# A change to a kernel

A Trainium2 kernel in raw Bass. Each change is traced through the code before it is run; then its result is given, and at the end why.

## The inputs

From the reference program:

~~~python
kernel_name = 'mk_conv_seq_d1_conv_nchw256_r4_849ad8'
_drawn_inputs = setup_inputs
def setup_inputs(seed: int=0):
    np.random.seed(seed)
    _w = jnp.asarray
    def _rec_inputs():
        import jax
        import jax.numpy as jnp
        _gk = jax.random.key(seed)
        x = -0.0003957 + 1 * jax.random.normal(jax.random.fold_in(_gk, 1), (16, 64, 56, 56), jnp.float32)
        return x
    x = _rec_inputs()
    def _L0_conv_setup():
        import jax, jax.numpy as jnp
        import numpy as np
        EPS = 1e-05
        CG_GROUPS = 4
        CG_ALPHA = 2.0
        def conv3x3(x, w, stride=1):
            return jax.lax.conv_general_dilated(x, w, window_strides=(stride, stride), padding=((1, 1), (1, 1)), dimension_numbers=('NCHW', 'OIHW', 'NCHW'))
        def qconv_cg(x, w, theta):
            cin = x.shape[1]
            base = cin // CG_GROUPS
            yp = conv3x3(x[:, :base], w[:, :base])
            yr = conv3x3(x[:, base:], w[:, base:])
            d = jax.nn.sigmoid(CG_ALPHA * (yp - theta[None, :, None, None]))
            return yp + d * yr
        def bn(x, gamma, beta, mean, var):
            inv = gamma * jax.lax.rsqrt(var + EPS)
            return x * inv[None, :, None, None] + (beta - mean * inv)[None, :, None, None]
        key = jax.random.key(seed)
        k0, k1, k2 = jax.random.split(key, 3)
        C = 64
        x = jax.random.normal(k0, (16, C, 56, 56), jnp.float32)
        scale = 1.0 / np.sqrt(C * 9)
        w_a = jax.random.normal(k1, (C, C, 3, 3), jnp.float32) * scale
        w_b = jax.random.normal(k2, (C, C, 3, 3), jnp.float32) * scale
        z = jnp.zeros((C,), jnp.float32)
        o = jnp.ones((C,), jnp.float32)
        return dict(x=x, w_a=w_a, theta_a=z, gamma_a=o, beta_a=z, mean_a=z, var_a=o, w_b=w_b, theta_b=z, gamma_b=o, beta_b=z, mean_b=z, var_b=o)
    _L0_conv_all = _L0_conv_setup()
    _L0_conv_in = {k: v for k, v in _L0_conv_all.items() if k in ('w_a', 'theta_a', 'gamma_a', 'beta_a', 'mean_a', 'var_a', 'w_b', 'theta_b', 'gamma_b', 'beta_b', 'mean_b', 'var_b')}
    del _L0_conv_all
    return {'x': x, 'L0_conv_w_a': _L0_conv_in['w_a'], 'L0_conv_theta_a': _L0_conv_in['theta_a'], 'L0_conv_gamma_a': _L0_conv_in['gamma_a'], 'L0_conv_beta_a': _L0_conv_in['beta_a'], 'L0_conv_mean_a': _L0_conv_in['mean_a'], 'L0_conv_var_a': _L0_conv_in['var_a'], 'L0_conv_w_b': _L0_conv_in['w_b'], 'L0_conv_theta_b': _L0_conv_in['theta_b'], 'L0_conv_gamma_b': _L0_conv_in['gamma_b'], 'L0_conv_beta_b': _L0_conv_in['beta_b'], 'L0_conv_mean_b': _L0_conv_in['mean_b'], 'L0_conv_var_b': _L0_conv_in['var_b']}
def setup_inputs(seed=0):
    import zlib
    import numpy as np
    out = dict(_drawn_inputs(seed))
    spreads = {'L0_conv_theta_a': (0.0, 0.428),
     'L0_conv_gamma_a': (1.0, 0.2),
     'L0_conv_beta_a': (0.0, 0.1),
     'L0_conv_mean_a': (0.0, 0.1),
     'L0_conv_var_a': (1.0, 0.2),
     'L0_conv_theta_b': (0.0, 0.352),
     'L0_conv_gamma_b': (1.0, 0.2),
     'L0_conv_beta_b': (0.0, 0.1),
     'L0_conv_mean_b': (0.0, 0.1),
     'L0_conv_var_b': (1.0, 0.2)}
    factors = {}
    for name, (base, spread) in spreads.items():
        noise = np.random.default_rng([zlib.crc32(name.encode()), seed]).standard_normal(out[name].shape)
        drawn = base * np.exp(spread * noise) if base else spread * noise
        out[name] = jnp.asarray(drawn.astype(out[name].dtype))
    for name, factor in factors.items():
        out[name] = (out[name] * factor).astype(out[name].dtype)
    return out
~~~

## The kernel

This version passes the check below.

~~~python
from contextlib import ExitStack
import concourse.bass as bass
from concourse import mybir
ALU = mybir.AluOpType
ACT = mybir.ActivationFunctionType
F32 = mybir.dt.float32
F32R = mybir.dt.float32r
P = 128
EPS = 1e-5
ALPHA = 2.0
GROUPS = 4
TAPS = 3
BANK = 512
GR = 16
ROWS = 2 * GR
BLK, BLK_B = 8, 9
SHORT, SHORT_PAIRS = 7, 2
YR_BANKS, YP_BANKS = 5, 3
TURNS = ((0, 1, 2, 3), (0, 3, 2, 1), (1, 0, 3, 2), (2, 1, 0, 3))
ROUND = len(TURNS)
OFFSET = (2, 0, 6, 12)
EARLY = 3
WARM = 7
W_BANK, W_STEPS = 4, (40, 50)
XH_IMGS, X_IMGS, H_IMGS, MIX, Z_RING, OUT_RING = 4, 5, 4, 4, 4, 4
MARGIN = 8
SOON = 4
def gated_conv_pair_kernel(nc, x, w_a, theta_a, gamma_a, beta_a, mean_a, var_a,
                           w_b, theta_b, gamma_b, beta_b, mean_b, var_b, out):
    B, C, H, W = x.shape
    assert C == GROUPS * GR and GROUPS * ROWS == P and B % 2 == 0
    SLOTS = H // 2
    XS = SLOTS + 1
    PITCH = W + 1
    HALF = BLK // 2
    HRING = H_IMGS * SLOTS
    EDGE = BLK
    assert BLK_B * PITCH - 1 <= BANK and SLOTS == 3 * BLK + HALF == 3 * BLK_B + 1 and B % EDGE == 0
    a_slots = []
    for pair in range(B // 2):
        size = SHORT if pair < SHORT_PAIRS else BLK
        for img in (2 * pair, 2 * pair + 1):
            a_slots += [[(img, t, size)] for t in range(0, SLOTS - size + 1, size)]
        if SLOTS % size:
            assert SLOTS % size == HALF
            a_slots.append([(2 * pair, SLOTS - HALF, HALF), (2 * pair + 1, SLOTS - HALF, HALF)])
    NA = len(a_slots)
    a_of = {(img, t): n for n, parts in enumerate(a_slots) for img, first, k in parts
            for t in range(first, first + k)}
    NB, NE = 3 * B, B // EDGE
    second = []
    for img in range(B):
        second += [("b", 3 * img + r) for r in range(3)]
        if img == EDGE:
            second.append(("e", 0))
    second[-4:] = [second[-3], second[-2], second[-4], second[-1], ("e", 1)]
    def b_slots(n):
        return n // 3, 1 + n % 3 * BLK_B, BLK_B
    def a_needed(blk):
        kind, n = blk
        if kind == "e":
            return a_of[(n + 1) * EDGE - 1, SLOTS - 1] + 1
        img, s0, k = b_slots(n)
        return max(a_of[img, t] for t in range(s0 - 1, s0 + k)) + 1
    order, place = [], {}
    for n in range(NA + len(second)):
        na = sum(kind == "a" for kind, m in order)
        nb = len(order) - na
        ready = nb < len(second) and na >= a_needed(second[nb]) and place["a", a_needed(second[nb]) - 1] + MARGIN <= n
        blk = second[nb] if na == NA or ready and order[-1][0] == "a" else ("a", na)
        place[blk] = n
        order.append(blk)
    TOTAL = len(order)
    assert TOTAL % ROUND == 0
    AHEAD = sum(kind == "a" for kind, n in order[:2 * ROUND])
    def turn(g, b):
        return TURNS[g].index(b % ROUND)
    def visited(g, visit):
        return visit // ROUND * ROUND + TURNS[g][visit % ROUND]
    def visits(g, b):
        return b // ROUND * ROUND + turn(g, b) + 1
    def bank_groups(b):
        return sorted(range(1, GROUPS), key=lambda g: turn(g, b) * 18 + OFFSET[g])
    def group_before(g, b):
        if g == 0 or g == bank_groups(b)[0]:
            return None
        return bank_groups(b)[bank_groups(b).index(g) - 1]
    def slots_of(blk):
        kind, n = blk
        return BLK_B if kind == "b" else EDGE if kind == "e" else sum(k for img, t, k in a_slots[n])
    def leading(blk):
        return 1 - slots_of(blk) % 2
    second_of = {blk: n for n, blk in enumerate(second)}
    def residual_done(img):
        return second_of["b", 3 * img + 2] + 1
    IN_BANK = (TOTAL - 3, TOTAL - 2)
    BY_TWO = len(second) - 2
    edge_sources = [n for n, parts in enumerate(a_slots) if parts[0][1] == 0 or parts[0][1] + parts[0][2] == SLOTS]
    chunks = []
    for parts in a_slots:
        img, t, k = parts[0]
        last = XS if t + k + HALF >= SLOTS else t + k + 1
        chunks.append((img, t + 1 if t else 0, last) if len(parts) == 1 else None)
    def chunks_needed(n):
        return sum(c is not None for c in chunks[:n + 1])
    with ExitStack() as ctx:
        def sb(name, shape, dt=F32):
            return ctx.enter_context(nc.sbuf_tensor(name, shape, dt))
        def sem(name):
            return ctx.enter_context(nc.semaphore(name))
        x32 = sb("x32", [P, X_IMGS * XS, W])
        x_hi = sb("x_hi", [P, XH_IMGS, 1 + XS * PITCH + 1], F32R)
        x_lo = sb("x_lo", [P, XH_IMGS, 1 + XS * PITCH + 1], F32R)
        h_hi = sb("h_hi", [P, 1 + HRING * PITCH + 1], F32R)
        h_lo = sb("h_lo", [P, 1 + HRING * PITCH + 1], F32R)
        mix = sb("mix", [P, MIX, BLK_B * W])
        z = sb("z", [P, Z_RING, BLK * W])
        rows_out = sb("rows_out", [P, OUT_RING, BLK_B * W])
        EDGE_COLS = 1 + EDGE * PITCH + 1
        NAT, PAD = C * TAPS * TAPS, (TAPS + 1) * TAPS * C * 2
        early = sb("early", [P, 2 * (NAT + PAD)])
        w_nat = [early[0:C, k * NAT:(k + 1) * NAT].rearrange("o (i a b) -> o i a b", a=TAPS, b=TAPS)
                 for k in range(2)]
        w_pad = [early[0:C, 2 * NAT + k * PAD:2 * NAT + (k + 1) * PAD].rearrange(
            "o (r b i q) -> o r b i q", r=TAPS + 1, b=TAPS, q=2) for k in range(2)]
        e_hi = sb("e_hi", [P, 2, EDGE_COLS], F32R)
        e_lo = sb("e_lo", [P, 2, EDGE_COLS], F32R)
        x_edge = early[:, 0:EDGE * W]
        w_hi = [sb(f"w_hi{k}", [P, 2 * TAPS, P], F32R) for k in range(2)]
        w_lo = [sb(f"w_lo{k}", [P, 2 * TAPS, P], F32R) for k in range(2)]
        w_edge_hi = sb("w_edge_hi", [P, 2 * TAPS, P], F32R)
        w_edge_lo = sb("w_edge_lo", [P, 2 * TAPS, P], F32R)
        ident = sb("ident", [C, C])
        prm_rows = sb("prm_rows", [10, C])
        prm_dup = sb("prm_dup", [10, C, 2])
        prm = sb("prm", [P, 2, 5])
        veps = sb("veps", [P, 2])
        rvar = sb("rvar", [P, 2])
        rstd0 = sb("rstd0", [P, 2])
        sq = sb("sq", [P, 2])
        corr = sb("corr", [P, 2])
        rstd = sb("rstd", [P, 2])
        inv = sb("inv", [P, 2])
        mi = sb("mi", [P, 2])
        shift = sb("shift", [P, 2])
        gate_bias = sb("gate_bias", [P, 2])
        probe = sb("probe", [P, 2])
        psum_flat = ctx.enter_context(nc.psum_tensor("acc", [P, 8 * BANK], F32))
        psum = psum_flat[:].rearrange("p (b n) -> p b n", n=BANK)
        w_landed = [sem(f"w_landed{c}") for c in "ab"]
        prm_landed = sem("prm_landed")
        ident_ready = sem("ident_ready")
        wpad_ready = sem("wpad_ready")
        wpad_odd_ready = sem("wpad_odd_ready")
        zeros_ready = sem("zeros_ready")
        warm_done = sem("warm_done")
        wt_ready = sem("wt_ready")
        whi_ready = sem("whi_ready")
        wlo_ready = sem("wlo_ready")
        prmdup_ready = sem("prmdup_ready")
        prmT_ready = sem("prmT_ready")
        rvar_ready = sem("rvar_ready")
        rstd0_ready = sem("rstd0_ready")
        prm_chain = sem("prm_chain")
        consts_ready = sem("consts_ready")
        xpads_zero = sem("xpads_zero")
        xcols_zero = sem("xcols_zero")
        probe_zero = sem("probe_zero")
        zlast_ready = sem("zlast_ready")
        hpads_zero = sem("hpads_zero")
        x_first = [sem(f"x_first{n}") for n in range(2)]
        x_second = sem("x_second")
        x_landed = [sem(f"x_landed{n}") for n in range(X_IMGS)]
        xhi0_ready = sem("xhi0_ready")
        xhi_ready = sem("xhi_ready")
        xlo_ready = sem("xlo_ready")
        visit_done = [sem(f"visit_done{g}") for g in range(GROUPS)]
        gate_ready = sem("gate_ready")
        gated_ready = sem("gated_ready")
        za_ready = sem("za_ready")
        zb_ready = sem("zb_ready")
        summed_ready = sem("summed_ready")
        hhi_ready = sem("hhi_ready")
        hlo_ready = sem("hlo_ready")
        out_ready = sem("out_ready")
        out_stored = [sem(f"out_stored{n}") for n in range(OUT_RING)]
        wedge_zero = sem("wedge_zero")
        wedge_ready = sem("wedge_ready")
        ecols_zero = sem("ecols_zero")
        edges_ready = sem("edges_ready")
        x_edge_landed = [sem(f"x_edge_landed{n}") for n in range(NE)]
        def slots(tile, t, k):
            return tile[:, 1 + t * PITCH:1 + (t + k) * PITCH].rearrange("p (s w) -> p s w", w=PITCH)
        def rows_of(bank, blk):
            first, k = bank * BANK, slots_of(blk)
            if leading(blk):
                at = psum_flat[:, first:first + k * PITCH]
            elif bank:
                at = psum_flat[:, first - 1:first - 1 + k * PITCH]
            else:
                return psum_flat[:, 0:k * PITCH].rearrange("p (s w) -> p s w", w=PITCH)[:, :, :W]
            return at.rearrange("p (s w) -> p s w", w=PITCH)[:, :, 1:]
        def yr_rows(b):
            return rows_of(b % YR_BANKS, order[b])
        def yp_rows(b):
            return rows_of(YR_BANKS + b % YP_BANKS, order[b])
        def mixed(b):
            return mix[:, b % MIX, 0:slots_of(order[b]) * W]
        def mix_rows(b):
            return mixed(b).rearrange("p (s w) -> p s w", w=W)
        def z_of(n):
            return z[:, n % Z_RING, 0:slots_of(("a", n)) * W]
        z_last = z[:, NA % Z_RING, 0:EDGE * W]
        def out_of(m):
            return rows_out[:, m % OUT_RING, 0:slots_of(second[m]) * W]
        def in_middle(tile, n):
            parts = a_slots[n]
            img, s, k = parts[0]
            t = (img % H_IMGS) * SLOTS + s
            if len(parts) == 1:
                return slots(tile, t, k)[:, :, 1:1 + W]
            pair = slots(tile, (img % H_IMGS) * SLOTS, 2 * SLOTS).rearrange("p (i s) w -> p i s w", i=2)
            return pair[:, :, s:s + k, 1:1 + W]
        def as_block(tile, n):
            if len(a_slots[n]) == 1:
                return tile.rearrange("p (s w) -> p s w", w=W)
            return tile.rearrange("p (i s w) -> p i s w", i=2, w=W)
        def x_chunk(n):
            img, s0, s1 = chunks[n]
            t = (img % X_IMGS) * XS
            return x32[:, t + s0:t + s1, :]
        def split_chunk(tile, n):
            img, s0, s1 = chunks[n]
            return slots(tile[:, img % XH_IMGS], s0, s1 - s0)[:, :, 1:1 + W]
        def edges_kept(eng, n):
            img, t, k = a_slots[n][0]
            img += len(a_slots[n]) - 1
            if n in edge_sources and img >= H_IMGS:
                kept = a_of[img - H_IMGS, t if t == 0 else SLOTS - 1]
                eng.wait_ge(edges_ready, 2 * (edge_sources.index(kept) + 1))
        block = ctx.enter_context(nc.Block())
        x_rows = x.rearrange("b c (s q) w -> b q c s w", q=2)
        out_rows = out.rearrange("b c (s q) w -> b q c s w", q=2)
        def rows_at(tile, slot0, dram, img, q, s0, s1):
            if q == 0:
                lo, hi, back = max(s0, 1), s1, 1
            else:
                lo, hi, back = s0, min(s1, SLOTS), 0
            return tile[q:P:2, slot0 + lo:slot0 + hi, :], dram[img, 1 - q, :, lo - back:hi - back, :]
        def load_x(eng, img, s0, s1, done, parities=(0, 1)):
            for q in parities:
                to, src = rows_at(x32, (img % X_IMGS) * XS, x_rows, img, q, s0, s1)
                eng.dma_start(to, src).then_inc(done, 16)
        def store_half(eng, m, q):
            kind, n = second[m]
            if kind == "e":
                to = out[n * EDGE:(n + 1) * EDGE, :, 0 if q else H - 1].rearrange("b c w -> c b w")
            else:
                img, s0, k = b_slots(n)
                to = out_rows[img, 1 - q, :, s0 - 1 + q:s0 - 1 + q + k]
            eng.dma_start(to, rows_out[q:P:2, m % OUT_RING, 0:slots_of(second[m]) * W].rearrange(
                "p (s w) -> p s w", w=W)).then_inc(out_stored[m % OUT_RING], 16)
        @block.sync
        def _(sp):
            def store(m):
                sp.wait_ge(out_ready, m + 1)
                for q in range(1 if m >= BY_TWO else 2):
                    store_half(sp, m, q)
            def load_x_edge(n):
                for q, row in ((0, H - 1), (1, 0)):
                    sp.dma_start(x_edge[q:P:2].rearrange("p (b w) -> p b w", w=W),
                                 x[n * EDGE:(n + 1) * EDGE, :, row].rearrange("b c w -> c b w")
                                 ).then_inc(x_edge_landed[n], 16)
            sp.dma_start(w_nat[0].rearrange("o i a b -> o (i a b)"),
                         w_a.rearrange("o i a b -> o (i a b)")).then_inc(w_landed[0], 16)
            sp.wait_ge(xpads_zero, 1)
            load_x(sp, 0, 0, SHORT + 1, x_first[0], (0,))
            load_x(sp, 0, SHORT + 1, 2 * SHORT + 1, x_second, (0,))
            load_x(sp, 0, 2 * SHORT + 1, XS, x_landed[0])
            sp.wait_ge(xpads_zero, 2)
            load_x(sp, 1, 0, SHORT + 1, x_first[1])
            sp.dma_start(w_nat[1].rearrange("o i a b -> o (i a b)"),
                         w_b.rearrange("o i a b -> o (i a b)")).then_inc(w_landed[1], 16)
            load_x(sp, 1, SHORT + 1, XS, x_landed[1])
            for img in range(2, X_IMGS):
                load_x(sp, img, 0, XS, x_landed[img])
            sp.wait_ge(wt_ready, 4)
            load_x_edge(0)
            for m, (kind, n) in enumerate(second):
                if kind == "b" and n % 3 == 0 and 0 < n and n // 3 - 1 + X_IMGS < B:
                    img = n // 3 - 1
                    sp.wait_ge(zb_ready, residual_done(img))
                    load_x(sp, img + X_IMGS, 0, XS, x_landed[img % X_IMGS])
                if kind == "b" and n == 3 * EDGE + 6:
                    sp.wait_ge(zb_ready, second_of["e", 0] + 1)
                    load_x_edge(1)
                store(m)
            for n in range(OUT_RING):
                sp.wait_ge(out_stored[n], 32 * len(range(n, len(second), OUT_RING)))
        @block.gpsimd
        def _(pool):
            nc.gpsimd.memset(h_lo[:, 0:BANK].bitcast(F32), 0.0).then_inc(zeros_ready, 1)
            nc.gpsimd.memset(ident[:], 0.0).then_inc(ident_ready, 1)
            pool.wait_ge(ident_ready, 1)
            nc.gpsimd.affine_select(out=ident[:], in_=ident[:], compare_op=ALU.not_equal, fill=1.0,
                                    base=0, pattern=[[-1, C]], channel_multiplier=1
                                    ).then_inc(ident_ready, 1)
            rows = [theta_a, gamma_a, beta_a, mean_a, var_a, theta_b, gamma_b, beta_b, mean_b, var_b]
            for n, v in enumerate(rows):
                pool.dma_start(prm_rows[n:n + 1, :], v.rearrange("(a c) -> a c", a=1)
                               ).then_inc(prm_landed, 16)
            for n, t in enumerate((h_hi, h_lo)):
                if t is h_lo:
                    pool.wait_ge(zeros_ready, 1)
                    pool.wait_ge(warm_done, 1)
                nc.gpsimd.memset(t[:, 0:1].bitcast(F32), 0.0)
                nc.gpsimd.memset(t[:, 1::PITCH].bitcast(F32), 0.0).then_inc(hpads_zero, 2)
            for n, t in enumerate((w_edge_hi, w_edge_lo)):
                nc.gpsimd.memset(t[:].bitcast(F32), 0.0).then_inc(wedge_zero, 1)
                pool.wait_ge(wedge_zero, n + 1)
                pool.wait_ge((whi_ready, wlo_ready)[n], 4)
                for c in range(2):
                    nc.gpsimd.tensor_copy(t[:, c * TAPS:(c + 1) * TAPS, c:P:2],
                                          (w_hi[1], w_lo[1])[n][:, c * TAPS:(c + 1) * TAPS, c:P:2]
                                          ).then_inc(wedge_ready, 1)
            for t in (e_hi, e_lo):
                nc.gpsimd.memset(t[:].bitcast(F32), 0.0).then_inc(ecols_zero, 1)
            pool.wait_ge(ecols_zero, 2)
            for n in edge_sources:
                img, s, k = a_slots[n][0]
                if img == EDGE and s == 0:
                    for g in range(GROUPS):
                        pool.wait_ge(visit_done[g], visits(g, place["e", 0]))
                pair = len(a_slots[n])
                for tile, h, ready in ((e_hi, h_hi, hhi_ready), (e_lo, h_lo, hlo_ready)):
                    pool.wait_ge(ready, (n + 1) * (2 if tile is e_lo else 1))
                    at, to = (SLOTS - 1, tile[:, 0]) if s else (0, tile[:, 1])
                    src = slots(h, (img % H_IMGS) * SLOTS, pair * SLOTS).rearrange("p (i s) w -> p i s w", i=pair)
                    nc.gpsimd.tensor_copy(slots(to, img % EDGE, pair), src[:, :, at]).then_inc(edges_ready, 1)
            m = len(second) - 1
            pool.wait_ge(za_ready, NA + 1)
            pool.wait_ge(x_edge_landed[NE - 1], 32)
            pool.wait_ge(out_stored[m % OUT_RING], 32 * (m // OUT_RING))
            nc.gpsimd.tensor_tensor(out_of(m), z_last, x_edge[:, :], ALU.add).then_inc(zlast_ready, 1)
        @block.tensor
        def _(pe):
            def weights(k, c, bank):
                pe.wait_ge(wpad_ready, 4 + 2 * k + 1 + c)
                pe.wait_ge(wpad_odd_ready, 2 * k + 1 + c)
                for dx in range(TAPS):
                    to = psum[:, bank, dx * P:(dx + 1) * P].rearrange("p (c q) -> p q c", q=2)
                    for mq in range(2):
                        last = pe.transpose(
                            to[:, mq], w_pad[k][:, 2 * c - mq + 1, dx].rearrange("o i q -> o (i q)"),
                            ident[:])
                last.then_inc(wt_ready, 1)
            pe.wait_ge(zeros_ready, 1)
            for n in range(WARM):
                mm = pe.matmul(psum[:, 0, :], h_lo[:, 0:P], h_lo[:, 0:BANK], start=True, stop=True)
            mm.then_inc(warm_done, 1)
            pe.wait_ge(ident_ready, 2)
            for c in range(2):
                weights(0, c, 6 + c)
            pe.wait_ge(warm_done, 1)
            def moving(blk, part, c, dx, g):
                kind, n = blk
                rows = slice(g * ROWS, (g + 1) * ROWS)
                back = 1 - leading(blk)
                if kind == "a":
                    tile = (x_hi, x_lo)[part]
                    parts = a_slots[n]
                    img, s, k = parts[0]
                    at = back + (s + c) * PITCH + dx
                    if len(parts) == 1:
                        return tile[rows, img % XH_IMGS, at:at + k * PITCH - back]
                    return tile[rows, img % XH_IMGS:img % XH_IMGS + 2, at:at + k * PITCH]
                if kind == "e":
                    return (e_hi, e_lo)[part][rows, c, dx:dx + EDGE * PITCH]
                img, s, k = b_slots(n)
                at = back + ((img % H_IMGS) * SLOTS + s - 1 + c) * PITCH + dx
                return (h_hi, h_lo)[part][rows, at:at + k * PITCH - back]
            def sums(bank, blk):
                kind, n = blk
                to = psum[:, bank, 0:slots_of(blk) * PITCH - 1 + leading(blk)]
                if kind == "a" and len(a_slots[n]) == 2:
                    return to.rearrange("p (i w) -> p i w", i=2)
                return to
            UNITS = 2 * TAPS * 3
            SPARE = SHORT * PITCH - 1
            def unit(g, b, u):
                kind, n = blk = order[b]
                hi, lo = {"a": (w_hi[0], w_lo[0]), "b": (w_hi[1], w_lo[1]), "e": (w_edge_hi, w_edge_lo)}[kind]
                kind3, tap = divmod(u, 2 * TAPS)
                part, w = ((0, hi), (0, lo), (1, hi))[kind3]
                c, dx = divmod(tap, TAPS)
                bank = YR_BANKS + b % YP_BANKS if g == 0 else b % YR_BANKS
                alone = g == 0
                return pe.matmul(sums(bank, blk), w[g * ROWS:(g + 1) * ROWS, tap],
                                 moving(blk, part, c, dx, g),
                                 start=(u == 0 and (alone or g == bank_groups(b)[0])),
                                 stop=(u == UNITS - 1 and (alone or g == bank_groups(b)[-1])))
            def begins(g, visit):
                return UNITS * visit + (0 if g == 0 and visit < EARLY else OFFSET[g])
            steps = {}
            for g in (1, 2, 3, 0):
                for visit in range(TOTAL):
                    for u in range(UNITS):
                        steps.setdefault(begins(g, visit) + u, []).append((g, visit, u))
            for step in sorted(steps):
                if step == 24:
                    pe.wait_ge(prmdup_ready, 2)
                    pe.transpose(psum[:, 7, 0:10], prm_dup[:].rearrange("n c q -> n (c q)"),
                                 ident[0:10, 0:10]).then_inc(prmT_ready, 1)
                if step in W_STEPS:
                    c = W_STEPS.index(step)
                    if c:
                        pe.wait_ge(wlo_ready, 3)
                    else:
                        pe.wait_ge(rvar_ready, 1)
                    weights(1, c, W_BANK)
                for g in (2, 3):
                    if step < OFFSET[g]:
                        if step == 0:
                            pe.wait_ge(xhi0_ready, 1)
                            pe.wait_ge(whi_ready, 1)
                        pe.matmul(psum[:, g - 1, 0:SPARE], w_hi[0][g * ROWS:(g + 1) * ROWS, 0],
                                  x_hi[g * ROWS:(g + 1) * ROWS, 0, 1:1 + SPARE], start=True, stop=True)
                for g, visit, u in steps[step]:
                    b = visited(g, visit)
                    kind, n = blk = order[b]
                    if u == 0 and g == bank_groups(b)[0]:
                        if kind == "a":
                            if n == 0:
                                pe.wait_ge(xhi0_ready, 1)
                                pe.wait_ge(whi_ready, 1)
                            else:
                                pe.wait_ge(xhi_ready, chunks_needed(n) - 1)
                        else:
                            pe.wait_ge(hhi_ready, a_needed((kind, n)))
                            if (kind, n) == ("b", 0):
                                pe.wait_ge(hpads_zero, 4)
                            if kind == "e":
                                pe.wait_ge(edges_ready, 2 * (edge_sources.index(a_needed(blk) - 1) + 1))
                                pe.wait_ge(wedge_ready, 4)
                        if b >= YR_BANKS:
                            pe.wait_ge(gated_ready, b - YR_BANKS + 1)
                    if b == 0 and g == 1 and u == TAPS:
                        pe.wait_ge(whi_ready, 2)
                    if b == 0 and g == 1 and u == 2 * TAPS:
                        pe.wait_ge(wlo_ready, 2)
                    if u == 4 * TAPS and g == bank_groups(b)[0]:
                        if kind == "a":
                            pe.wait_ge(xlo_ready, chunks_needed(n))
                        else:
                            pe.wait_ge(hlo_ready, 2 * a_needed((kind, n)))
                    if u == 0 and group_before(g, b):
                        pe.wait_ge(visit_done[group_before(g, b)], visits(group_before(g, b), b))
                    if g == 0 and u == 0 and b >= YP_BANKS:
                        pe.wait_ge(gate_ready, b - YP_BANKS + 1)
                        was, m = order[b - YP_BANKS]
                        if was == "a":
                            pe.wait_ge(za_ready, m + 1)
                        else:
                            pe.wait_ge(zb_ready, second_of[was, m] + 1)
                    if g == 0 and u == 0 and b == 1:
                        pe.wait_ge(wlo_ready, 2)
                    if g == 0 and u == 0 and b == 2:
                        pe.wait_ge(rvar_ready, 1)
                    if u == 0 and b == 4 and g == bank_groups(b)[0]:
                        pe.wait_ge(whi_ready, 4)
                        pe.wait_ge(wlo_ready, 4)
                    mm = unit(g, b, u)
                    if u == UNITS - 1:
                        mm.then_inc(visit_done[g], 1)
        @block.scalar
        def _(act):
            def weights_hi(k, c, bank):
                act.wait_ge(wt_ready, 2 * k + c + 1)
                nc.scalar.activation(w_hi[k][:, c * TAPS:(c + 1) * TAPS].rearrange("p t m -> p (t m)"),
                                     psum[:, bank, 0:TAPS * P], ACT.Copy).then_inc(whi_ready, 1)
            def weights_odd(k):
                act.wait_ge(w_landed[k], 16)
                for lo, hi in ((0, 2), (2, 3)):
                    nc.scalar.activation(w_pad[k][:, lo:hi, :, :, 1],
                                         w_nat[k][:, :, lo:hi].rearrange("o i a b -> o a b i"),
                                         ACT.Copy).then_inc(wpad_odd_ready, 1)
            def split_hi(n):
                if chunks[n] is None:
                    return
                img, s0, s1 = chunks[n]
                if img == 1 and s0 == 0:
                    act.wait_ge(x_first[1], 32)
                elif img == 0 and s0 == SHORT + 1:
                    act.wait_ge(x_second, 32)
                elif s0 == (2 * SHORT + 1, SHORT + 1, 0)[min(img, 2)]:
                    act.wait_ge(x_landed[img % X_IMGS], 32 * (img // X_IMGS + 1))
                nc.scalar.activation(split_chunk(x_hi, n), x_chunk(n), ACT.Copy).then_inc(xhi_ready, 1)
            act.wait_ge(xpads_zero, 1)
            load_x(nc.scalar, 0, 0, SHORT + 1, x_first[0], (1,))
            load_x(nc.scalar, 0, SHORT + 1, 2 * SHORT + 1, x_second, (1,))
            weights_odd(0)
            act.wait_ge(xcols_zero, 1)
            for c in range(2):
                weights_hi(0, c, 6 + c)
            split_hi(1)
            split_hi(2)
            act.wait_ge(probe_zero, 1)
            nc.scalar.activation(probe[:, 0:1], probe[:, 0:1], ACT.Sqrt)
            for n in range(3, SOON):
                split_hi(n)
            weights_odd(1)
            act.wait_ge(rvar_ready, 2)
            nc.scalar.activation(rstd0[:], rvar[:], ACT.Sqrt).then_inc(rstd0_ready, 1)
            nc.scalar.activation(probe[:, 1:2], probe[:, 1:2], ACT.Sigmoid)
            for n in range(SOON, AHEAD - 2):
                split_hi(n)
            act.wait_ge(consts_ready, 1)
            def gate(b):
                kind, n = order[b]
                k = 0 if kind == "a" else 1
                act.wait_ge(visit_done[0], visits(0, b))
                if b >= MIX:
                    was, m = order[b - MIX]
                    if was == "a":
                        act.wait_ge(hlo_ready, 2 * (m + 1))
                    else:
                        act.wait_ge(summed_ready, b - MIX + 1)
                nc.scalar.activation(mix_rows(b), yp_rows(b), ACT.Sigmoid, scale=ALPHA,
                                     bias=gate_bias[:, k:k + 1]).then_inc(gate_ready, 1)
                if kind == "a":
                    if n >= Z_RING:
                        act.wait_ge(summed_ready, place["a", n - Z_RING] + 1)
                    nc.scalar.activation(z_of(n).rearrange("p (s w) -> p s w", w=W), yp_rows(b), ACT.Identity,
                                         scale=inv[:, 0:1], bias=shift[:, 0:1]).then_inc(za_ready, 1)
                elif b == TOTAL - 1:
                    nc.scalar.activation(z_last.rearrange("p (s w) -> p s w", w=W), yp_rows(b), ACT.Identity,
                                         scale=inv[:, 1:2], bias=shift[:, 1:2]).then_inc(za_ready, 1)
            def finish(b):
                kind, n = order[b]
                act.wait_ge(summed_ready, b + 1)
                if kind == "a":
                    if n == 0:
                        act.wait_ge(hpads_zero, 4)
                    edges_kept(act, n)
                    nc.scalar.activation(in_middle(h_hi, n), as_block(mixed(b), n), ACT.Relu
                                         ).then_inc(hhi_ready, 1)
                    return
                m = second_of[kind, n]
                if b == TOTAL - 1:
                    nc.scalar.activation(out_of(m), out_of(m), ACT.Relu).then_inc(out_ready, 1)
                else:
                    nc.scalar.activation(out_of(m), out_of(m), ACT.Relu, bias=shift[:, 1:2]).then_inc(out_ready, 1)
                if m >= BY_TWO:
                    act.wait_ge(out_ready, m + 1)
                    store_half(nc.scalar, m, 1)
            def split_ahead(first):
                for kind, n in order[first:first + ROUND]:
                    if kind == "a":
                        split_hi(n)
            for c in range(2):
                gate(c)
                weights_hi(1, c, W_BANK)
                split_hi(AHEAD - 2 + c)
            for first in range(0, TOTAL, ROUND):
                late = first + ROUND == TOTAL
                for b in range(first if first else 2, first + ROUND - late):
                    gate(b)
                if late:
                    finish(first)
                    gate(TOTAL - 1)
                for b in range(first + late, first + ROUND):
                    finish(b)
                split_ahead(first + 2 * ROUND)
        @block.vector
        def _(dve):
            def zero_x_pads(lo, hi):
                pads = x32[:, lo * XS:hi * XS].rearrange("p (i s) w -> p i s w", s=XS)
                nc.vector.memset(pads[:, :, 0:XS:XS - 1, :], 0.0).then_inc(xpads_zero, 1)
            zero_x_pads(0, 1)
            zero_x_pads(1, X_IMGS)
            for t in (x_hi, x_lo):
                nc.vector.memset(t[:, :, 0].bitcast(F32), 0.0)
                last = nc.vector.memset(t[:, :, 1::PITCH].bitcast(F32), 0.0)
            last.then_inc(xcols_zero, 1)
            nc.vector.memset(probe[:], 0.0).then_inc(probe_zero, 1)
            def weights_even(k):
                dve.wait_ge(w_landed[k], 16)
                for lo, hi in ((0, 1), (1, 3)):
                    nc.vector.tensor_copy(w_pad[k][:, lo + 1:hi + 1, :, :, 0],
                                          w_nat[k][:, :, lo:hi].rearrange("o i a b -> o a b i")
                                          ).then_inc(wpad_ready, 1)
            for k in range(2):
                for q in range(2):
                    nc.vector.memset(w_pad[k][:, TAPS * q, :, :, q], 0.0).then_inc(wpad_ready, 1)
            weights_even(0)
            def weights_lo(k, c, bank):
                dve.wait_ge(whi_ready, 2 * k + c + 1)
                part = w_hi[k][:, c * TAPS:(c + 1) * TAPS].rearrange("p t m -> p (t m)")
                nc.vector.tensor_tensor(w_lo[k][:, c * TAPS:(c + 1) * TAPS].rearrange("p t m -> p (t m)"),
                                        psum[:, bank, 0:TAPS * P], part.bitcast(F32),
                                        ALU.subtract).then_inc(wlo_ready, 1)
            chain = [0]
            def link(ins):
                chain[0] += 1
                ins.then_inc(prm_chain, 1)
                dve.wait_ge(prm_chain, chain[0])
            def batch_norms():
                dve.wait_ge(prmT_ready, 1)
                nc.vector.tensor_copy(prm[:].rearrange("p k n -> p (k n)"), psum[:, 7, 0:10]
                                      ).then_inc(rvar_ready, 1)
                dve.wait_ge(rvar_ready, 1)
                theta, gamma, beta, mean, var = (prm[:, :, n] for n in range(5))
                link(nc.vector.tensor_scalar(veps[:], var, EPS, None, ALU.add))
                nc.vector.reciprocal(rvar[:], veps[:]).then_inc(rvar_ready, 1)
                dve.wait_ge(rstd0_ready, 1)
                link(nc.vector.tensor_tensor(sq[:], rstd0[:], rstd0[:], ALU.mult))
                link(nc.vector.tensor_tensor(corr[:], sq[:], veps[:], ALU.mult))
                link(nc.vector.tensor_scalar(corr[:], corr[:], -0.5, 1.5, ALU.mult, ALU.add))
                link(nc.vector.tensor_tensor(rstd[:], rstd0[:], corr[:], ALU.mult))
                link(nc.vector.tensor_tensor(inv[:], gamma, rstd[:], ALU.mult))
                link(nc.vector.tensor_tensor(mi[:], mean, inv[:], ALU.mult))
                link(nc.vector.tensor_tensor(shift[:], beta, mi[:], ALU.subtract))
                nc.vector.tensor_scalar(gate_bias[:], theta, -ALPHA, None, ALU.mult
                                        ).then_inc(consts_ready, 1)
            def split_lo(n):
                if chunks[n] is None:
                    return
                if n:
                    dve.wait_ge(xhi_ready, chunks_needed(n) - 1)
                else:
                    dve.wait_ge(xhi0_ready, 1)
                nc.vector.tensor_tensor(split_chunk(x_lo, n), x_chunk(n), split_chunk(x_hi, n).bitcast(F32),
                                        ALU.subtract).then_inc(xlo_ready, 1)
            dve.wait_ge(x_first[0], 32)
            nc.vector.tensor_copy(split_chunk(x_hi, 0), x_chunk(0)).then_inc(xhi0_ready, 1)
            for c in range(2):
                weights_lo(0, c, 6 + c)
            for n in range(SOON):
                split_lo(n)
            dve.wait_ge(prm_landed, 160)
            for q in range(2):
                nc.vector.tensor_copy(prm_dup[:, :, q], prm_rows[:]).then_inc(prmdup_ready, 1)
            weights_even(1)
            batch_norms()
            for n in range(SOON, AHEAD - 2):
                split_lo(n)
            for c in range(2):
                weights_lo(1, c, W_BANK)
                split_lo(AHEAD - 2 + c)
            def gated(b):
                dve.wait_ge(gate_ready, b + 1)
                last = bank_groups(b)[-1]
                dve.wait_ge(visit_done[last], visits(last, b))
                nc.vector.tensor_tensor(mix_rows(b), mix_rows(b), yr_rows(b), ALU.mult).then_inc(gated_ready, 1)
            def row_free(m):
                if m >= OUT_RING:
                    dve.wait_ge(out_stored[m % OUT_RING], 32 * (m // OUT_RING))
            def out_rows_of(m):
                return out_of(m).rearrange("p (s w) -> p s w", w=W)
            def with_input(b):
                kind, n = order[b]
                if kind == "a" or b == TOTAL - 1:
                    return
                m = second_of[kind, n]
                dve.wait_ge(gate_ready, b + 1)
                if b not in IN_BANK:
                    row_free(m)
                if kind == "e":
                    dve.wait_ge(x_edge_landed[n], 32)
                    was = x_edge.rearrange("p (s w) -> p s w", w=W)
                else:
                    img, s, k = b_slots(n)
                    t = (img % X_IMGS) * XS + s
                    was = x32[:, t:t + k, :]
                to = yp_rows(b) if b in IN_BANK else out_rows_of(m)
                nc.vector.scalar_tensor_tensor(to, yp_rows(b), inv[:, 1:2], was, ALU.mult, ALU.add
                                               ).then_inc(zb_ready, 1)
            def summed(b):
                kind, n = order[b]
                dve.wait_ge(gated_ready, b + 1)
                if kind == "a":
                    dve.wait_ge(za_ready, n + 1)
                    nc.vector.scalar_tensor_tensor(mixed(b), mixed(b), inv[:, 0:1], z_of(n), ALU.mult, ALU.add
                                                   ).then_inc(summed_ready, 1)
                else:
                    m = second_of[kind, n]
                    if b == TOTAL - 1:
                        dve.wait_ge(zlast_ready, 1)
                    else:
                        dve.wait_ge(zb_ready, m + 1)
                    if b in IN_BANK:
                        row_free(m)
                        nc.vector.scalar_tensor_tensor(out_rows_of(m), mix_rows(b), inv[:, 1:2], yp_rows(b),
                                                       ALU.mult, ALU.add).then_inc(summed_ready, 1)
                        return
                    nc.vector.scalar_tensor_tensor(out_of(m), mixed(b), inv[:, 1:2], out_of(m), ALU.mult, ALU.add
                                                   ).then_inc(summed_ready, 1)
            def low_parts(b):
                kind, n = order[b]
                if kind != "a":
                    return
                dve.wait_ge(hhi_ready, n + 1)
                edges_kept(dve, n)
                images = len(a_slots[n])
                for i in range(images):
                    part = [in_middle(h_lo, n), as_block(mixed(b), n), in_middle(h_hi, n).bitcast(F32)]
                    if images == 2:
                        part = [t[:, i] for t in part]
                    nc.vector.scalar_tensor_tensor(part[0], part[1], 0.0, part[2], ALU.max, ALU.subtract
                                                   ).then_inc(hlo_ready, 2 // images)
            def split_ahead(first):
                for kind, n in order[first:first + ROUND]:
                    if kind == "a":
                        split_lo(n)
            for first in range(0, TOTAL, ROUND):
                for b in range(first, first + 3):
                    with_input(b)
                for b in range(first, first + 3):
                    gated(b)
                    summed(b)
                with_input(first + 3)
                gated(first + 3)
                summed(first + 3)
                for b in range(first, first + ROUND):
                    low_parts(b)
                split_ahead(first + 2 * ROUND)
_PARAMS = [f"L0_conv_{n}_{c}" for c in "ab" for n in ("w", "theta", "gamma", "beta", "mean", "var")]
_INS = ["x"] + _PARAMS
def kernel(**inputs):
    import numpy as _np
    import concourse.bacc as _bacc
    from concourse import mybir as _mybir
    from concourse.bass_utils import run_bass_kernel_spmd as _run
    nc = _bacc.Bacc("TRN2", target_bir_lowering=False, num_devices=1)
    arrays, args = {}, []
    for name in _INS:
        a = _np.ascontiguousarray(inputs[name])
        arrays[f"in_{name}_dram"] = a
        args.append(nc.dram_tensor(f"in_{name}_dram", a.shape, _mybir.dt.from_np(a.dtype), kind="ExternalInput").ap())
    shape = inputs["x"].shape
    args.append(nc.dram_tensor("out_0_dram", shape, _mybir.dt.from_np(_np.dtype("float32")), kind="ExternalOutput").ap())
    gated_conv_pair_kernel(nc, *args)
    r = _run(nc, [arrays], core_ids=[0])
    return r.results[0]["out_0_dram"]
~~~

## The check

Each version is built for the chip and then run in the instruction-level simulator with its race detector on. The run must end, and the outputs must be finite and agree with the reference within bounds. A version can fail by a data race, a semaphore race, a deadlock, NaN or inf, wrong values, a read of memory that it has not written, or a refusal by the build. The simulator fills memory that was never written with NaN and refuses most reads of bytes that still belong to an earlier tile. The race detector takes semaphore waits and drains, with what follows from them, as order. Queue order serves between TensorE's matmuls and transposes, except in the row-tile case below; on another engine it does not order a compute instruction's write after an earlier compute instruction's read, whatever the distance. It also counts as data races, when nothing orders them, two engines on one PSUM bank and 32-partition quadrant, reads included; two matmuls from different row tiles of one tiling mode into one bank and quadrant; and two Pool instructions in which different Q7 cores both read or both write the same 16 partitions, the cores being counted from each operand's start partition. A wait on an engine's compute instruction covers its earlier compute instructions. Most reads of SBUF or PSUM bytes last written under another tensor's name are refused, padding included.

## Change 1, to the kernel above

~~~diff
--- before.py
+++ after.py
@@ -38,7 +38,7 @@
     assert BLK_B * PITCH - 1 <= BANK and SLOTS == 3 * BLK + HALF == 3 * BLK_B + 1 and B % EDGE == 0
     a_slots = []
     for pair in range(B // 2):
-        size = SHORT if pair < SHORT_PAIRS else BLK
+        size = BLK if pair < B // 2 - SHORT_PAIRS else SHORT
         for img in (2 * pair, 2 * pair + 1):
             a_slots += [[(img, t, size)] for t in range(0, SLOTS - size + 1, size)]
         if SLOTS % size:
@@ -274,14 +274,14 @@
             sp.dma_start(w_nat[0].rearrange("o i a b -> o (i a b)"),
                          w_a.rearrange("o i a b -> o (i a b)")).then_inc(w_landed[0], 16)
             sp.wait_ge(xpads_zero, 1)
-            load_x(sp, 0, 0, SHORT + 1, x_first[0], (0,))
-            load_x(sp, 0, SHORT + 1, 2 * SHORT + 1, x_second, (0,))
-            load_x(sp, 0, 2 * SHORT + 1, XS, x_landed[0])
+            load_x(sp, 0, 0, BLK + 1, x_first[0], (0,))
+            load_x(sp, 0, BLK + 1, 2 * BLK + 1, x_second, (0,))
+            load_x(sp, 0, 2 * BLK + 1, XS, x_landed[0])
             sp.wait_ge(xpads_zero, 2)
-            load_x(sp, 1, 0, SHORT + 1, x_first[1])
+            load_x(sp, 1, 0, BLK + 1, x_first[1])
             sp.dma_start(w_nat[1].rearrange("o i a b -> o (i a b)"),
                          w_b.rearrange("o i a b -> o (i a b)")).then_inc(w_landed[1], 16)
-            load_x(sp, 1, SHORT + 1, XS, x_landed[1])
+            load_x(sp, 1, BLK + 1, XS, x_landed[1])
             for img in range(2, X_IMGS):
                 load_x(sp, img, 0, XS, x_landed[img])
             sp.wait_ge(wt_ready, 4)
@@ -386,7 +386,7 @@
                     return to.rearrange("p (i w) -> p i w", i=2)
                 return to
             UNITS = 2 * TAPS * 3
-            SPARE = SHORT * PITCH - 1
+            SPARE = BLK * PITCH
             def unit(g, b, u):
                 kind, n = blk = order[b]
                 hi, lo = {"a": (w_hi[0], w_lo[0]), "b": (w_hi[1], w_lo[1]), "e": (w_edge_hi, w_edge_lo)}[kind]
@@ -490,14 +490,14 @@
                 img, s0, s1 = chunks[n]
                 if img == 1 and s0 == 0:
                     act.wait_ge(x_first[1], 32)
-                elif img == 0 and s0 == SHORT + 1:
+                elif img == 0 and s0 == BLK + 1:
                     act.wait_ge(x_second, 32)
-                elif s0 == (2 * SHORT + 1, SHORT + 1, 0)[min(img, 2)]:
+                elif s0 == (2 * BLK + 1, BLK + 1, 0)[min(img, 2)]:
                     act.wait_ge(x_landed[img % X_IMGS], 32 * (img // X_IMGS + 1))
                 nc.scalar.activation(split_chunk(x_hi, n), x_chunk(n), ACT.Copy).then_inc(xhi_ready, 1)
             act.wait_ge(xpads_zero, 1)
-            load_x(nc.scalar, 0, 0, SHORT + 1, x_first[0], (1,))
-            load_x(nc.scalar, 0, SHORT + 1, 2 * SHORT + 1, x_second, (1,))
+            load_x(nc.scalar, 0, 0, BLK + 1, x_first[0], (1,))
+            load_x(nc.scalar, 0, BLK + 1, 2 * BLK + 1, x_second, (1,))
             weights_odd(0)
             act.wait_ge(xcols_zero, 1)
             for c in range(2):
~~~

### Trace

1. The diff, hunk by hunk.
   - `size` per pair: the 7-slot blocks move from pairs 0-1 to pairs 6-7. This changes `a_slots`, `a_of`, `chunks`, `edge_sources`, `order` and `place`.
   - SP's first loads: image 0 is cut at slots 9 and 17, image 1 at slot 9 (`x_first`, `x_second`, `x_landed`).
   - `SPARE`: 398 becomes 456 columns, written to banks 1 and 2.
   - `split_hi`: its wait keys become 9 and 17.
   - ACT's own two loads get the same cuts.

2. Counts. Pairs 0-5 give 3+3+1 = 7 blocks each, 42 in all. Pairs 6-7 give 4 per image, 16 in all. NA = 58 as before, `second` has 50 entries and TOTAL = 108, a multiple of 4. The asserts hold.

3. Do chunks, loads and wait keys agree? Image 0 chunks are (0,9), (9,17), (17,29), since 16+8+4 reaches 28. The loads are cut identically. n=1 has s0=9 and waits `x_second`; n=2 has s0=17 and waits `x_landed[0]`; n=3 waits `x_first[1]`; n=4 has s0=9 and waits `x_landed[1]`. Later images key on 0, including the 7-slot ones. Each semaphore receives 16 per parity, 32 together. This closes.

4. Does the spare matmul read unwritten columns? It reads x_hi columns 1..456. Chunk 0 writes slots 0-8, columns up to 513, and `t[:, :, 1::PITCH]` zeroes the pads before `xhi0_ready`. 456 fp32 fit a bank. Spare g=2 writes bank 1 and g=3 bank 2, which b=1 and b=2 later open with the same row groups and `start`. This closes.

5. Does the prologue stall? n=6 is now the pair block with `chunks[6] = None`, so both splits return. The order starts with nine `a` blocks, so AHEAD = 8. n=7 waits `x_landed[2]`, issued with no dependence on compute beyond DVE's first pad memsets (`xpads_zero`). b=6 waits `xhi_ready` at chunks_needed(6)-1 = 5, met by chunks 1-5. Step 50's `wlo_ready` 3 needs ACT's `gate(0)`, whose visit ends at step 17. This closes.

6. Order, by hand. Positions 0-8 are a0..a8; then 9 b0, 10 a9, 11 b1, 12 a10. At 13, b2 needs a6 at place 6, and 6+8 = 14, so a11 goes there and b2 takes 14. Alternation follows: 19 a14, 20 b5, 31 a20. Extra `a` blocks occur only at 38 (b14 waits for a20+8 = 39), 51 and 64. Middle: 46 a28, 57 a34, 65 b26, 67 e0, 72 a42. End: 96 a54, 97 b41, 98 a55, 99 b42, 100 a56, 101 b43, 102 a57. Then na == NA and the rest follows without the margin test: 103 b45, 104 b46, 105 b44, 106 b47, 107 e1.

7. Do x reloads deadlock? The split of image j+5 must come after b(3j+2) has finished on ACT. For j=0, b2 is at 14 and a17 at 25; its split runs after finish(19). For j=4, b14 is at 39 and a31 at 51, split after finish(43). For j=10, b32 is at 79 and a54 at 96, split after finish(91). These close.

8. Do ring reuses race? x_hi of image 4 starts with a14 at 19 and is split after finish(11), while the last reader of image 0 is a6 at 6. Image 12 (a42 at 72) replaces image 8, last read by a34 at 57. For h, a42 at 72 follows b26 at 65, and its edge copies are awaited through `edges_kept`; Pool is released by e0 at 67. These close through `summed_ready`, which follows `gated_ready` and all visits.

9. Does every second-conv block get its h rows before PE blocks on them? `MARGIN` keeps producer and consumer two rounds apart, but `na == NA` bypasses it. Take b46 at 104: `b_slots(46)` = (15, 10, 9), so it needs slots 9..18 of image 15. Image 15 now has 7-slot blocks a54..a57; slot 18 lies in a56 (slots 14-20). a_needed = 57, so PE runs `pe.wait_ge(hhi_ready, 57)`, and a56 is at place 100.

10. When does PE meet that wait? 104 % 4 = 0, so bank_groups starts with g=1 (turn 0). Its visit begins at step 18*104 + 0 = 1872, and g=1 is issued first within a step. Group 0's visit 103 begins at 18*103+2 = 1856 and ends at step 1873. So PE stops at 1872 with units 16 and 17 of group 0's visit 103 unissued, and `visit_done[0]` cannot pass 103.

11. Who gives `hhi_ready` 57? ACT's `finish(100)`. In round first=100, `late` is false (104 is not 108), so ACT runs gate(100)..gate(103) before any finish. `gate(103)` waits `visit_done[0]` at visits(0,103) = 104. That needs PE past step 1873. PE waits for finish(100), finish(100) stands behind gate(103), and gate(103) waits for PE: a cycle.

12. Check against the earlier layout. There the pair blocks at the end force extra `a` blocks at 38-42 and at 93, which puts a56 at 97 and a57 at 99. Slot 18 of image 15 also lies in a56 there, finished in round 96, whose last gate needs only visit 99 of group 0. The same wait was met; only the placement moved across the round boundary at 100.

13. Other tail blocks: b45 at 103 needs a55 at 98, finished in round 96 once group 0's visit 99 ends at step 1801, ahead of b45's first wait at 1818. It passes, so the stall comes at b46.

14. Forecast: splits, loads, PSUM widths and rings hold. The wait cycle between PE at step 1872 and ACT's `gate(103)` is independent of timing, with no earlier fault found. The run should stop in deadlock near the end.

Verdict before the run: it deadlocks (chance of passing: 4 in 100).

### Result

The version deadlocked.

~~~text
DeadlockException: Deadlock detected!
simulate(): machine quiescent with 8 timeline(s) still parked — deadlock:
  Core 0: ACT waits for PE, PE waits for ACT.
  Core 0: ACT is stuck at I-9746 (EventSemaphore, just before kernel.py:528): visit_done0 (Sem133) is 103 and must be >= 104. PE I-8684 (Matmult, kernel.py:398) would add 1, but comes 8 instructions after I-8676, where PE is stuck; 4 more instructions would add to it.
  Core 0: PE is stuck at I-8676 (EventSemaphore, just before kernel.py:398): hhi_ready (Sem142) is 56 and must be >= 57. ACT I-9749 (Activation, kernel.py:545) would add 1, but comes 2 instructions after I-9746, where ACT is stuck; 1 more instruction would add to it.
  Core 0: SP is stuck at I-242 (DMACopy, kernel.py:261): out_ready (Sem144) is 44 and must be >= 45. ACT I-9751 (Activation, kernel.py:552) would add 1, but comes 3 instructions after I-9746, where ACT is stuck; 5 more instructions would add to it.
  Core 0: PL is stuck at I-403 (TensorCopy, kernel.py:339): hhi_ready (Sem142) is 56 and must be >= 58. ACT I-9749 (Activation, kernel.py:545) would add 1, but comes 2 instructions after I-9746, where ACT is stuck; 1 more instruction would add to it.
  Core 0: DVE is stuck at I-10823 (TensorTensor, kernel.py:654): visit_done2 (Sem135) is 103 and must be >= 104. PE I-8700 (Matmult, kernel.py:398) would add 1, but comes 23 instructions after I-8676, where PE is stuck; 4 more instructions would add to it.
~~~

## Trying a fix

Steps 9 to 11 found this: PE's `hhi_ready` 56 of 57 is a56, `finish(100)`, queued behind ACT's `gate(103)`, whose `visit_done0` is 103 of 104. A repair must run `finish(100)` before `gate(103)`; the `late` rule already does so one round later and keeps the layout.

~~~diff
--- before.py
+++ after.py
@@ -563,10 +563,10 @@
                 split_hi(AHEAD - 2 + c)
             for first in range(0, TOTAL, ROUND):
-                late = first + ROUND == TOTAL
+                late = first + 2 * ROUND >= TOTAL
                 for b in range(first if first else 2, first + ROUND - late):
                     gate(b)
                 if late:
                     finish(first)
-                    gate(TOTAL - 1)
+                    gate(first + ROUND - 1)
                 for b in range(first + late, first + ROUND):
                     finish(b)
~~~

`finish(100)` needs `summed(100)`, whose last group, 3, ends at step 1865, before PE's wait at 1872; DVE needs only `gate(100)` and `gate(101)` by then. The `hlo_ready` 114 wait comes at 1884, after group 3's visit 103 ends at 1883, and b47's `hhi_ready` 58 wait is also at 1884. That margin of one step, and the untested last round, are the remaining risks; both appear to hold. Chance of passing: 88 in 100.

The patched version passed the check.

The pass confirms that the wait cycle is gone and that the one-step margin and the last round hold in the simulator; the patched version was not run on a chip. The patch cures the fault and keeps the new layout whole. In round 100 it gives up running `gate(103)` ahead of `summed(100)` and `finish(100)`. The try's "must" is too strong: the code that builds `order`, where `na == NA` bypasses `MARGIN`, is another place to mend.

## Why change 1 failed

The rule comes from the code: each engine reaches its waits in program order, so a producer must not stand behind a wait that only its waiting consumer can release. Before the change, the placement of the last `a` blocks protected these lines: they were finished in a round whose gates needed nothing from PE beyond the consumer's first wait. A chip would hang too, by the same waits (not run).

The trace in hindsight. Steps 9 to 11 decided it and hold. `out_ready` 44 also fits step 6, since b0 to b42 and e0 make 44 before place 100. Step 12 says of the earlier layout that the pair blocks "force extra `a` blocks at 38-42 and at 93"; that list omits place 33, where b12 waits for a17 at 26+8 = 34. Its places 97 and 99 for a56 and a57 are right. Step 13 has a55 finished once group 0's visit 99 ends at step 1801, but `finish(98)` also needs `summed(98)`, whose last group, 2, ends its visit 99 at step 1805; that is still ahead of 1818, so b45 does pass. The failing run ended at the deadlock; the patched version ran through rounds 100 and 104 with no race found.

To carry over. When a change resizes or reorders blocks that a generated schedule places, recompute the final placements, especially where a condition such as `na == NA` bypasses the margin. Then check whether any consumer's wait stands, in its engine's order, ahead of an instruction that the producer needs, directly or through the waits queued before it.
